# A change to a kernel

A Trainium2 kernel in Tile for eight cores. Each change is traced through the code before it is run; then its result is given, and at the end why.

## The inputs

From the reference program:

~~~python
kernel_name = 'mk_hybrid_d1_jaxref_r8_71bbf6'
~~~

The reference program's inputs, by name, type and shape, before any split over the cores:

~~~text
L0_attn_a_in_features: bfloat16 [8, 512, 128]
L0_attn_a_w_q: bfloat16 [1024, 128]
L0_attn_a_w_k: bfloat16 [1024, 128]
L0_attn_a_w_v: bfloat16 [1024, 128]
L0_attn_a_w_o: bfloat16 [128, 1024]
L0_attn_b_Wq: bfloat16 [16, 128, 64]
L0_attn_b_Wk: bfloat16 [16, 128, 64]
L0_attn_b_Wv: bfloat16 [16, 128, 64]
L0_attn_b_Wo: bfloat16 [1024, 128]
L0_attn_b_gamma: bfloat16 [128]
L0_attn_b_beta: bfloat16 [128]
L0_ffn_Win: bfloat16 [128, 64]
L0_ffn_bin_: bfloat16 [64]
L0_ffn_W1: bfloat16 [64, 16]
L0_ffn_b1: bfloat16 [64, 16]
L0_ffn_W2: bfloat16 [64, 16]
L0_ffn_b2: bfloat16 [64]
L0_ffn_Wout: bfloat16 [64, 128]
L0_ffn_bout: bfloat16 [128]
~~~

## The kernel

This version passes the check below.

~~~python
import heapq
from concourse import bass, mybir
F32 = mybir.dt.float32
BF16 = mybir.dt.bfloat16
ACT = mybir.ActivationFunctionType
ALU = mybir.AluOpType
ENG = mybir.EngineType
AX = mybir.AxisListType.X
def input_shard_spec():
    cores = ("core_a", "core_b", "hbm")
    return {
        "L0_attn_a_in_features": (cores, None, None),
        "L0_attn_b_Wq": (cores, None, None),
        "L0_attn_b_Wk": (cores, None, None),
    }
PE_COL = 0.53
WINDOW = 250
POOL_RSTD = ("l3_2", "l3_3", "y0", "y1", "l4_0", "l4_1")
TUNE = {}
LAT = {"PE": 190, "DVE": 130, "ACT": 150, "POOL": 170, "DMA": 0}
def c_pe(cols, n=1):
    return {"PE": max(cols * PE_COL, 27.0 * n)}
def dve_ps(n):
    return 66 + n / 0.96
def act_ps(n):
    return 51 + 0.833 * n
class Op:
    __slots__ = ("cost", "fn", "reads", "writes", "take", "give", "bias", "deps", "succ", "prio", "eng", "end", "idx", "start", "after", "name", "ready0", "rdy", "rank")
    def __init__(self, name, cost, fn, reads, writes, take, give, bias, ready0):
        self.name, self.cost, self.fn, self.reads, self.writes = name, cost, fn, reads, writes
        self.take, self.give, self.bias, self.ready0 = take, give, bias, ready0
        self.deps, self.succ, self.after = set(), [], set()
class Plan:
    def __init__(self):
        self.ops = []
    def op(self, name, cost, fn, r=(), w=(), take=None, give=None, bias=0.0, ready=0.0):
        o = Op(name, cost, fn, tuple(r), tuple(w), take, give, bias, ready)
        self.ops.append(o)
        return o
    def schedule(self, slots, caps):
        last_w, readers = {}, {}
        for i, o in enumerate(self.ops):
            o.idx = i
            for k in o.reads:
                if k in last_w:
                    o.deps.add(last_w[k])
                readers.setdefault(k, []).append(o)
            for k in o.writes:
                if k in last_w:
                    o.deps.add(last_w[k])
                for q in readers.pop(k, ()):
                    if q is not o:
                        o.deps.add(q)
                last_w[k] = o
            o.deps.discard(o)
            for d in o.deps:
                d.succ.append(o)
        for o in reversed(self.ops):
            c = min(o.cost.values())
            o.prio = c + max([s.prio + 160 for s in o.succ], default=0.0)
            o.rank = o.bias + TUNE.get(o.idx, 0) - o.prio
            o.rdy = None
        free = {kind: [(0.0, s) for s in ids] for kind, ids in slots.items()}
        last_give = {}
        held, place = {}, {}
        count = {}
        tfree = {"PE": 0.0, "DVE": 0.0, "ACT": 0.0, "POOL": 0.0, "DMA": 0.0}
        pend = {o.idx: len(o.deps) for o in self.ops}
        avail = [o for o in self.ops if not o.deps]
        order = []
        left = len(self.ops)
        while left:
            cand = []
            for o in avail:
                base = o.ready0
                slot = None
                if o.take:
                    tag, kind = o.take
                    grp = tag.split(".", 1)[0]
                    cap = caps.get(grp)
                    if not free[kind] or (cap and count.get(grp, 0) >= cap):
                        continue
                    slot = min(free[kind])
                    base = max(base, slot[0])
                if o.rdy is None:
                    o.rdy = [(e, c, max([d.end + (0 if d.eng == e and e in ("PE", "POOL") else LAT[d.eng]) for d in o.deps], default=0.0)) for e, c in o.cost.items()]
                end, t, e, c = min([(max(base, r, tfree[e]) + c, max(base, r, tfree[e]), e, c) for e, c, r in o.rdy])
                cand.append((t, o.rank, o, e, c, slot))
            assert cand, "stuck"
            t0 = min(cand, key=lambda q: (q[0], q[1]))
            t, _, o, e, c, slot = min((q for q in cand if q[3] == t0[3] and q[0] <= t0[0] + max(min(WINDOW, 0.5 * t0[4]), 0.35 * t0[4])), key=lambda q: (q[1], q[0]))
            o.start, o.end, o.eng = t, t + c, e
            tfree[e] = t + c
            if o.take:
                tag, kind = o.take
                free[kind].remove(slot)
                held[tag] = (kind, slot[1])
                place[tag] = slot[1]
                if slot[1] in last_give:
                    o.after.add(last_give[slot[1]])
                g = tag.split(".")[0]
                count[g] = count.get(g, 0) + 1
            if o.give:
                kind, s = held.pop(o.give)
                free[kind].append((o.end + 60, s))
                last_give[s] = o
                count[o.give.split(".")[0]] -= 1
            order.append((t, o, e))
            avail.remove(o)
            left -= 1
            for s in o.succ:
                pend[s.idx] -= 1
                if not pend[s.idx]:
                    avail.append(s)
        return order, place, max(o.end for o in self.ops)
    def emission(self, order):
        queues = {e: [] for e in ("DMA", "ACT", "DVE", "POOL", "PE")}
        n = 0
        for _, o, e in order:
            queues[e].append(o)
            n += 1
        done, pos, out = set(), {e: 0 for e in queues}, []
        while len(out) < n:
            for e, q in queues.items():
                if pos[e] < len(q) and all(d.idx in done for d in q[pos[e]].deps | q[pos[e]].after):
                    o = q[pos[e]]
                    pos[e] += 1
                    done.add(o.idx)
                    out.append(o)
                    break
            else:
                raise AssertionError("no order")
        return out
class Slots:
    def __init__(self):
        self.tiles, self.place = {}, {}
    def __call__(self, tag):
        return self.tiles[self.place[tag]]
def kernel(tc, ins, outs):
    nc = tc.nc
    x_in = ins["L0_attn_a_in_features"]
    out = outs[0]
    plan, ps = Plan(), Slots()
    op = plan.op
    V, A, G, T = nc.vector, nc.scalar, nc.gpsimd, nc.tensor
    with (
        tc.sbuf_pool(name="const", bufs=1) as cp,
        tc.psum_pool(name="ps", bufs=1) as pp,
    ):
        def sb(name, shape, dt=BF16):
            return cp.tile(shape, dt, name=name)
        for i in range(8):
            ps.tiles["M%d" % i] = pp.tile([128, 512], F32, name="psM%d" % i)
        ff = lambda n: ins["L0_ffn_" + n]
        x0 = sb("x0", [128, 4, 128])
        wqa, wka, wva = (sb(n, [128, 8, 128]) for n in ("wqa", "wka", "wva"))
        woa = sb("woa", [128, 1024])
        wqb, wkb = sb("wqb", [128, 2, 64]), sb("wkb", [128, 2, 64])
        win1, w1bc = sb("win1", [128, 64]), sb("w1bc", [128, 1024])
        wout, wout2 = sb("wout", [64, 128]), sb("wout2", [128, 128])
        w2, win0 = sb("w2", [128, 8]), sb("win0", [128, 64])
        w1n, b1n, wbn = (sb(n, [64, 16]) for n in ("w1n", "b1n", "wbn"))
        binc_, binc, b2, bout = sb("binc_", [64, 1]), sb("binc", [64, 1], F32), sb("b2", [64, 1]), sb("bout", [1, 128])
        wvb, wob = sb("wvb", [128, 16, 64]), sb("wob", [128, 8, 128])
        gam, bet = sb("gam", [128, 128]), sb("bet", [128, 128])
        sy, sc = nc.sync.dma_start, nc.scalar.dma_start
        wv3 = lambda n: ins["L0_attn_a_w_" + n][:, :].rearrange("(p c) i -> p c i", p=128)
        hde = lambda n: ins["L0_attn_b_W" + n][:, :, :].rearrange("h d e -> d h e")
        sy(out=x0[:], in_=x_in[0].rearrange("(t p) d -> p t d", p=128))
        sc(out=wqb[:], in_=hde("q"))
        sy(out=wkb[:], in_=hde("k"))
        sc(out=wqa[:], in_=wv3("q"))
        sy(out=wka[:], in_=wv3("k"))
        sc(out=woa[:], in_=ins["L0_attn_a_w_o"][:, :])
        nc.scalar.preload_act_table_set("natural_log_exp_and_others")
        sy(out=w1n[:], in_=ff("W1")[:, :])
        sy(out=b1n[:], in_=ff("b1")[:, :])
        sy(out=binc_[:], in_=ff("bin_")[:].unsqueeze(1))
        sy(out=win1[:], in_=ff("Win")[:, :])
        sy(out=win0[:], in_=ff("Win")[0, :].partition_broadcast(128))
        sy(out=wva[:], in_=wv3("v"))
        sy(out=w1bc[1:128], in_=ff("W1")[:, :].rearrange("m h -> (m h)").partition_broadcast(127))
        ident = sb("ident", [128, 128])
        dummy = sb("dummy", [128, 512])
        epst = sb("epst", [128, 2], F32)
        vb = sb("vb", [128, 4, 132])
        va = sb("va", [128, 4, 16, 65])
        one1, one_col = sb("one1", [1, 128]), sb("one_col", [128, 1])
        V.memset(one_col[:], 1.0)
        V.memset(ident[:], 1.0)
        V.memset(dummy[:], 0.0)
        G.affine_select(ident[:], ident[:], pattern=[[1, 128]], compare_op=ALU.is_equal, fill=0.0, base=0, channel_multiplier=-1)
        tri = sb("tri", [128, 128])
        V.memset(tri[:], 1.0)
        G.affine_select(tri[:], tri[:], pattern=[[1, 128]], compare_op=ALU.is_ge, fill=0.0, base=0, channel_multiplier=-1)
        dup = sb("dup", [64, 64, 2])
        V.tensor_copy(dup[:], ident[0:64, 0:64].unsqueeze(2).to_broadcast([64, 64, 2]))
        mhalf = sb("mhalf", [128, 2], F32)
        G.memset(mhalf[:], -0.5)
        V.memset(epst[:, 0:1], 1e-5)
        V.memset(epst[:, 1:2], 1e-3)
        V.memset(vb[:, :, 128:129], 1.0)
        V.memset(va[:, :, :, 64:65], 1.0)
        V.memset(one1[:], 1.0)
        G.tensor_copy(binc[:], binc_[:])
        G.tensor_scalar(wbn[:], w1n[:], binc[:], None, ALU.mult)
        G.tensor_tensor(wbn[:], wbn[:], b1n[:], ALU.add)
        sy(out=w1bc[0:1, :], in_=wbn[:])
        sy(out=wout[:], in_=ff("Wout")[:, :])
        sy(out=w2[:], in_=ff("W2")[:, :].rearrange("m (k c) -> (m k) c", k=2))
        sy(out=b2[:], in_=ff("b2")[:].unsqueeze(1))
        sy(out=bout[:], in_=ff("bout")[:].unsqueeze(0))
        sy(out=wvb[:], in_=hde("v"))
        sy(out=bet[:], in_=ins["L0_attn_b_beta"][:].partition_broadcast(128))
        sy(out=wob[:], in_=ins["L0_attn_b_Wo"][:, :].rearrange("(c p) d -> p c d", p=128))
        sy(out=gam[:], in_=ins["L0_attn_b_gamma"][:].partition_broadcast(128))
        xnT1, tq = sb("xnT1", [128, 512]), sb("tq", [128, 512])
        x1, x2, x3 = (sb(n, [128, 4, 128], F32) for n in ("x1", "x2", "x3"))
        x4 = sb("x4", [128, 514])
        X4 = [0, 128, 256, 386]
        lsum = sb("lsum", [128, 68], F32)
        xn3 = sb("xn3", [128, 4, 128])
        xnT2, xnT3, xnT4 = (sb(n, [128, 512]) for n in ("xnT2", "xnT3", "xnT4"))
        x2b = sb("x2b", [128, 4, 128], F32)
        ah = sb("ah", [128, 16, 128])
        amat, bmat = sb("amat", [128, 128]), sb("bmat", [128, 128])
        woT = sb("woT", [128, 8, 128])
        w2o, winc = sb("w2o", [128, 8, 128]), sb("winc", [128, 8, 64, 2])
        cb = sb("cb", [128, 128], F32)
        wind = sb("wind", [128, 64])
        w2s, g0 = sb("w2s", [128, 8], F32), sb("g0", [64, 128])
        def cols(t):
            return slice(t * 128, t * 128 + 128)
        def bf(tag, n):
            return ps(tag)[:, 0 : (n + 1) // 2].bitcast(BF16)
        def evac(name, tag, dst, src, n, r, w, bias=0.0, give=True, eng=("DVE", "ACT"), half=False):
            cost = {}
            if "DVE" in eng:
                cost["DVE"] = dve_ps(n / 2 if half else n)
            if "ACT" in eng:
                cost["ACT"] = act_ps(n)
            op(name, cost, lambda e: (V.tensor_copy if e == "DVE" else A.copy)(dst(), src()), r, w, give=tag if give else None, bias=bias)
        def ln(name, x, xk, ts, which=0, bias=0.0, bf_src=False, xn=None, xnT=None, one=False, pool=False):
            n = len(ts)
            st, mv = sb("st_" + name, [128, n, 6], F32), sb("mv_" + name, [128, n, 2], F32)
            lg, rs = sb("lg_" + name, [128, n], F32), sb("rs_" + name, [128, n], F32)
            k = lambda s: s + "_" + name
            for j, t in enumerate(ts):
                op(k("stats"), {"DVE": 202}, lambda e, j=j, t=t: V.bn_stats(st[:, j, :], x[:, t, :]), [xk(t)], [k("st%d" % j)], bias=bias, ready=2850 if bf_src else 0)
                op(k("aggr"), {"DVE": 75}, lambda e, j=j: V.bn_aggr(mv[:, j, :], st[:, j, :]), [k("st%d" % j)], [k("mv%d" % j)], bias=bias)
            mk, eps = [k("mv%d" % j) for j in range(n)], (1e-5, 1e-3)[which]
            if pool:
                def f(e):
                    G.tensor_scalar(lg[:], mv[:, :, 1], eps, None, ALU.add)
                    G.tensor_tensor(rs[:], lg[:], mhalf[:, 0:n], ALU.pow)
                op(k("rs"), {"POOL": 445 + 160 * n}, f, mk, [k("rs")], bias=bias)
            else:
                op(k("ln"), {"ACT": 188}, lambda e: A.activation(lg[:], mv[:, :, 1], ACT.Ln, bias=epst[:, which : which + 1]), mk, [k("lg")], bias=bias)
                op(k("rs"), {"ACT": 95}, lambda e: A.activation(rs[:], lg[:], ACT.Exp, scale=-0.5), [k("lg")], [k("rs")], bias=bias)
            if xnT is None:
                return mv, rs
            first = 0
            if xn is None:
                xn, first = sb("xn_" + name, [128, n, 128]), ts[0]
            f0 = 0
            if one:
                f0 = 1
                for t in ts:
                    G.memset(xn[:, t - first, 0:1], 1.0)
            tag = "mm." + k("pt")
            for j, t in enumerate(ts):
                op(k("xn"), {"DVE": 225} if bf_src else {"DVE": 257, "POOL": 760}, lambda e, j=j, t=t: (G if e == "POOL" else V).tensor_scalar(xn[:, t - first, f0:], x[:, t, f0:], mv[:, j, 0:1], rs[:, j : j + 1], ALU.subtract, ALU.mult),
                   [xk(t), k("mv%d" % j), k("rs")], [k("xn%d" % t)], bias=bias)
            for j, t in enumerate(ts):
                op(k("tr"), c_pe(128), lambda e, j=j, t=t: T.transpose(bf(tag, n * 128)[:, cols(j)], xn[:, t - first, :], ident[:]), [k("xn%d" % t)] + [k("pt0")] * (j > 0), [k("pt%d" % j)], take=(tag, "M") if j == 0 else None, bias=bias)
            evac(k("xnT"), tag, lambda: xnT[:, ts[0] * 128 : (ts[-1] + 1) * 128], lambda: bf(tag, n * 128), n * 128, [k("pt%d" % j) for j in range(n)], [k("xnT%d" % t) for t in ts], bias=bias, half=True)
        SAFE = 76.0
        ones_f = sb("ones_f", [128, 128], F32)
        G.memset(ones_f[:], 1.0)
        def gate(name, a, ak, scale, gt, value, bias):
            C, D, acc = sb("C_" + name, [128, 128]), sb("D_" + name, [128, 128]), sb("acc_" + name, [128, 1], F32)
            k = lambda q: q + "_g" + name
            tags = ["mm." + k(q) for q in ("pc", "pd", "pe")]
            op(k("pc"), c_pe(128), lambda e: T.matmul(ps(tags[0])[:, :128], lhsT=a, rhs=a, start=True, stop=True), [ak], [k("pc")], take=(tags[0], "M"), bias=bias)
            evac(k("C"), tags[0], lambda: C[:], lambda: ps(tags[0])[:, :128], 128, [k("pc")], [k("C")], bias=bias)
            op(k("pd"), c_pe(128), lambda e: T.matmul(ps(tags[1])[:, :128], lhsT=C[:], rhs=C[:], start=True, stop=True), [k("C")], [k("pd")], take=(tags[1], "M"), bias=bias)
            op(k("acc"), {"ACT": 250}, lambda e: A.activation(D[:], ps(tags[1])[:, :128], ACT.Square, accum_out=acc[:]), [k("pd")], [k("acc")], give=tags[1], bias=bias)
            op(k("pe"), {"PE": 130}, lambda e: T.matmul(ps(tags[2])[:, 0:1], lhsT=ones_f[:], rhs=acc[:], start=True, stop=True), [k("acc")], [k("pe")], take=(tags[2], "M"), bias=bias)
            op(k("gate"), {"DVE": 70}, lambda e: V.tensor_scalar(gt, ps(tags[2])[:, 0:1], (SAFE / (128.0 * scale)) ** 8, value, ALU.is_le, ALU.mult), [k("pe")], [k("gate")], give=tags[2], bias=bias)
            return k("gate")
        gates = sb("gates", [128, 3], F32)
        def fold_a():
            def f(e):
                for c in range(8):
                    T.matmul(ps("mm.pa")[:, :128], lhsT=wqa[:, c, :], rhs=wka[:, c, :], start=c == 0, stop=c == 7)
            op("pa", c_pe(1024), f, [], ["pa"], take=("mm.pa", "M"), ready=4900)
            evac("amat", "mm.pa", lambda: amat[:], lambda: ps("mm.pa")[:, :128], 128, ["pa"], ["amat"])
            gate("a", amat[:], "amat", 1.0 / 32.0, gates[:, 0:1], 1.0 / 32.0, 0.0)
        def fold_v():
            wov = woa[:].rearrange("o (p c) -> o p c", c=8)
            def f(e):
                for c in range(8):
                    T.transpose(bf("mm.pw", 1024)[:, cols(c)], wov[:, :, c], ident[:])
            op("pw", c_pe(1024), f, [], ["pw"], take=("mm.pw", "M"), ready=6100)
            evac("woT", "mm.pw", lambda: woT[:].rearrange("p c j -> p (c j)"), lambda: bf("mm.pw", 1024), 1024, ["pw"], ["woT"], half=True)
            def f2(e):
                for c in range(8):
                    T.matmul(ps("mm.pb")[:, :128], lhsT=wva[:, c, :], rhs=woT[:, c, :], start=c == 0, stop=c == 7)
            op("pb", c_pe(1024), f2, ["woT"], ["pb"], take=("mm.pb", "M"), ready=6500)
            evac("bmat", "mm.pb", lambda: bmat[:], lambda: ps("mm.pb")[:, :128], 128, ["pb"], ["bmat"])
        ahm, ahg = sb("ahm", [128, 2, 128]), sb("ahg", [128, 2, 128])
        def fold_b(bias):
            for src, nme in ((wqb, "wqT"), (wkb, "wkT")):
                dst = sb(nme, [128, 128])
                tag = "mm." + nme
                op("tr_" + nme, c_pe(128), lambda e, tag=tag, src=src: T.transpose(bf(tag, 128), src[:].rearrange("p h e -> p (h e)"), ident[:]), [], ["p" + nme], take=(tag, "M"), bias=bias, ready=3400)
                evac(nme, tag, lambda dst=dst: dst[:], lambda tag=tag: bf(tag, 128), 128, ["p" + nme], [nme], bias=bias, half=True)
                if nme == "wqT":
                    wqT = dst
                else:
                    wkT = dst
            for h in range(2):
                r = slice(64 * h, 64 * h + 64)
                tag = "mm.pah%d" % h
                op("pah", c_pe(128), lambda e, r=r, tag=tag: T.matmul(ps(tag)[:, :128], lhsT=wqT[r, :], rhs=wkT[r, :], start=True, stop=True), ["wqT", "wkT"], ["pah%d" % h], take=(tag, "M"), bias=bias)
                evac("ahm", tag, lambda h=h: ahm[:, h, :], lambda tag=tag: ps(tag)[:, :128], 128, ["pah%d" % h], ["ahm%d" % h], bias=bias)
                gk = gate("b%d" % h, ahm[:, h, :], "ahm%d" % h, 0.125, gates[:, 1 + h : 2 + h], 1.0, bias)
                op("ahg", {"DVE": 170, "ACT": 300}, lambda e, h=h: V.tensor_scalar(ahg[:, h, :], ahm[:, h, :], gates[:, 1 + h : 2 + h], None, ALU.mult) if e == "DVE" else A.mul(ahg[:, h, :], ahm[:, h, :], gates[:, 1 + h : 2 + h]), ["ahm%d" % h, gk], ["ahg%d" % h], bias=bias)
            def f(e):
                with tc.collective(replica_groups=[list(range(8))], shared_outs=[ah[:]], sems=1) as cc:
                    (recv,) = cc.sems
                    cc.remote_dma_broadcast_einops(ah[:].rearrange("p (r h) j -> p r (h j)", r=8), ahg[:].rearrange("p h j -> p (h j)"), remote_sem=recv, repeat="R p f -> S p R f")
                    cc.wait_inc(recv, 16, acquire=[ah[:]])
            op("send_ah", {"POOL": 500}, f, ["ahg0", "ahg1"], ["ahs"], bias=bias)
            op("recv_ah", {"DMA": 2300}, lambda e: None, ["ahs"], ["ah"], bias=bias)
        def ffn_weights(bias):
            rd = 9000
            op("wind", {"DVE": 100}, lambda e: V.tensor_tensor(wind[:], win1[:], win0[:], ALU.subtract), [], ["wind"], bias=bias, ready=6500)
            op("wind0", {"DVE": 80}, lambda e: V.memset(wind[0:1, :], 1.0), ["wind"], ["wind"], bias=bias)
            for i in range(2):
                ms = slice(32 * i, 32 * i + 32)
                op("winc", {"DVE": 600, "POOL": 1230}, lambda e, i=i, ms=ms: (V if e == "DVE" else G).tensor_tensor(winc[:, :, ms, :], wind[:, ms].unsqueeze(1).unsqueeze(3).to_broadcast([128, 8, 32, 2]), w1bc[:, 512 * i : 512 * i + 512].rearrange("p (m k c) -> p c m k", k=2, c=8), ALU.mult), ["wind"], ["winc%d" % i], bias=bias, ready=9700)
            op("w2s", {"DVE": 70}, lambda e: V.tensor_copy(w2s[:], w2[:]), [], ["w2s"], bias=bias, ready=10200)
            op("pwo", c_pe(128), lambda e: T.matmul(ps("mm.pwo")[:, :128], lhsT=dup[:].rearrange("p m k -> p (m k)"), rhs=wout[:], start=True, stop=True), [], ["pwo"], take=("mm.pwo", "M"), bias=bias, ready=9700)
            evac("wout2", "mm.pwo", lambda: wout2[:], lambda: ps("mm.pwo")[:, :128], 128, ["pwo"], ["wout2"], bias=bias)
            op("w2o", {"POOL": 1850}, lambda e: (V if e == "DVE" else G).tensor_tensor(w2o[:], wout2[:].unsqueeze(1).to_broadcast([128, 8, 128]), w2s[:].unsqueeze(2).to_broadcast([128, 8, 128]), ALU.mult), ["w2s", "wout2"], ["w2o"], bias=bias)
            op("g0", {"DVE": 135}, lambda e: V.tensor_scalar(g0[:], b2[:].to_broadcast([64, 128]), 1.0, None, ALU.mult), [], ["g0"], bias=bias, ready=10400)
            def f(e):
                T.matmul(ps("mm.pcb")[:, :128], lhsT=g0[:], rhs=wout[:], start=True, stop=False)
                T.matmul(ps("mm.pcb")[:, :128], lhsT=one1[:], rhs=bout[:], start=False, stop=True)
            op("pcb", c_pe(256), f, ["g0"], ["pcb"], take=("mm.pcb", "M"), bias=bias)
            evac("cb", "mm.pcb", lambda: cb[:], lambda: ps("mm.pcb")[:, :128], 128, ["pcb"], ["cb"], bias=bias)
        xcs = [sb("xc%d" % t, [128, 128], F32) for t in range(4)]
        hs = [sb("h%d" % t, [128, 8, 128]) for t in range(4)]
        def ffn(name, x, xk, xnT, xnk, t, dst, dk, bias=0.0):
            k = lambda s: s + "_" + name
            xc, h = xcs[t], hs[t]
            op(k("xc"), {"POOL": 409}, lambda e: G.tensor_tensor(xc[:], x[:, t, :], cb[:], ALU.add), [xk, "cb"], [k("xc")], bias=bias + 600)
            tu = ["mm." + k("u%d" % i) for i in range(2)]
            def fu(e, i):
                for c in range(4 * i, 4 * i + 4):
                    T.matmul(ps(tu[i])[:, cols(c - 4 * i)], lhsT=winc[:, c].rearrange("p m k -> p (m k)"), rhs=xnT[:, cols(t)], start=True, stop=True)
            def f2(e):
                for c in range(8):
                    T.matmul(ps("mm." + k("pf"))[:, :128], lhsT=h[:, c, :], rhs=w2o[:, c, :], start=c == 0, stop=c == 7)
            hv = lambda c0, c1: h[:, c0:c1, :].rearrange("p c q -> p (c q)")
            op(k("u0"), c_pe(512), lambda e: fu(e, 0), [xnk, "winc0", "winc1"], [k("u0")], take=(tu[0], "M"), bias=bias)
            op(k("u1"), c_pe(512), lambda e: fu(e, 1), [xnk, "winc0", "winc1"], [k("u1")], take=(tu[1], "M"), bias=bias)
            def relu(i):
                def f(e):
                    if e == "DVE":
                        V.tensor_scalar(hv(4 * i, 4 * i + 4), ps(tu[i])[:], 0.0, None, ALU.max)
                    else:
                        A.activation(hv(4 * i, 4 * i + 4), ps(tu[i])[:], ACT.Relu)
                op(k("h%d" % i), {"DVE": 598, "ACT": 478}, f, [k("u%d" % i)], [k("h%d" % i)], give=tu[i], bias=bias)
            relu(0)
            relu(1)
            op(k("pf"), c_pe(1024), f2, [k("h0"), k("h1"), "w2o"], [k("pf")], take=("mm." + k("pf"), "M"), bias=bias)
            op(k("dst"), {"DVE": 200}, lambda e: V.tensor_tensor(dst, ps("mm." + k("pf"))[:, :128], xc[:], ALU.add), [k("pf"), k("xc")], [dk], give="mm." + k("pf"), bias=bias)
        def proj_a(ts):
            n = len(ts)
            cs = slice(ts[0] * 128, (ts[-1] + 1) * 128)
            xk = ["xnT%d_l1_%d" % (t, ts[0]) for t in ts]
            q, v = "mm.ptq%d" % ts[0], "mm.pvb%d" % ts[0]
            op("ptq", c_pe(n * 128), lambda e: T.matmul(ps(q)[:, : n * 128], lhsT=amat[:], rhs=xnT1[:, cs], start=True, stop=True), xk + ["amat"], [q], take=(q, "M"))
            evac("tq", q, lambda: tq[:, cs], lambda: ps(q)[:, : n * 128], n * 128, [q], ["tq%d" % t for t in ts])
            def f(e):
                for j, t in enumerate(ts):
                    T.matmul(ps(v)[:, cols(j)], lhsT=xnT1[:, cols(t)], rhs=bmat[:], start=True, stop=True)
            op("pvb", c_pe(n * 128), f, xk + ["bmat"], [v], take=(v, "M"))
            evac("vb", v, lambda: vb[:, ts[0] : ts[0] + n, 0:128], lambda: ps(v)[:, : n * 128].rearrange("p (t j) -> p t j", j=128), n * 128, [v], ["vb%d" % t for t in ts])
        def attn_a(t, bias):
            w = (t + 1) * 128
            ts_, tp = "S.a%d" % t, "pv.a%d" % t
            pe = sb("pea_%d" % t, [128, 4, 128])
            l1 = ["xnT%d_l1_%d" % (kt, 2 * (kt // 2)) for kt in range(t + 1)]
            def f(e):
                for kt in range(t + 1):
                    T.matmul(ps(ts_)[:, cols(kt)], lhsT=xnT1[:, cols(kt)], rhs=tq[:, cols(t)], start=True, stop=True)
            def f2(e):
                for kt in range(t + 1):
                    T.matmul(ps(tp)[:, 0:129], lhsT=pe[:, kt, :], rhs=vb[:, kt, 0:129], start=kt == 0, stop=kt == t)
            k = lambda s: "%sa%d" % (s, t)
            op(k("s"), c_pe(w), f, l1 + ["tq%d" % t], [k("s")], take=(ts_, "M"), bias=bias)
            op(k("exp"), {"ACT": act_ps(w) + 93}, lambda e: A.activation(pe[:, 0 : t + 1, :].rearrange("p a q -> p (a q)"), ps(ts_)[:, :w], ACT.Exp, scale=gates[:, 0:1]), [k("s"), "gate_ga"], [k("pe")], give=ts_, bias=bias)
            op(k("mask"), {"POOL": 238, "DVE": 140}, lambda e: G.affine_select(pe[:, t, :], pe[:, t, :], pattern=[[1, 128]], compare_op=ALU.is_ge, fill=0.0, base=0, channel_multiplier=-1) if e == "POOL" else V.tensor_tensor(pe[:, t, :], pe[:, t, :], tri[:], ALU.mult), [k("pe")], [k("pe")], bias=bias)
            op(k("pv"), c_pe((t + 1) * 129), f2, [k("pe")] + ["vb%d" % kt for kt in range(t + 1)], [k("pv")], take=(tp, "M"), bias=bias)
            op(k("rcp"), {"DVE": 71}, lambda e: V.reciprocal(lsum[:, 64 + t : 65 + t], ps(tp)[:, 128:129]), [k("pv")], [k("rcp")], bias=bias)
            op(k("x1"), {"DVE": 263}, lambda e: V.scalar_tensor_tensor(x1[:, t, :], ps(tp)[:, 0:128], lsum[:, 64 + t : 65 + t], x0[:, t, :], ALU.mult, ALU.add), [k("rcp")], ["x1_%d" % t], give=tp, bias=bias)
        thb = [sb("th%d" % t, [128, 16, 128]) for t in range(4)]
        pexps = [sb("pexp%d" % t, [128, 4 * (t + 1), 512]) for t in range(4)]
        ctxs = [sb("ctx%d" % t, [128, 16, 64]) for t in range(4)]
        def proj_b(t, bias):
            xk = "xnT%d_l3_%d" % (t, t)
            op("x2b%d" % t, {"POOL": 381}, lambda e: G.tensor_tensor(x2b[:, t, :], x2[:, t, :], bet[:], ALU.add), ["x2_%d" % t], ["x2b%d" % t], bias=bias + 6000)
            th = thb[t]
            for q4 in range(4):
                tag = "mm.th%d_%d" % (t, q4)
                def f(e, q4=q4, tag=tag):
                    for c in range(4):
                        T.matmul(ps(tag)[:, cols(c)], lhsT=ah[:, q4 * 4 + c, :], rhs=xnT3[:, cols(t)], start=True, stop=True)
                op("pth", c_pe(512), f, [xk, "ah"], [tag], take=(tag, "M"), bias=bias)
                evac("th", tag, lambda q4=q4: th[:, q4 * 4 : q4 * 4 + 4, :].rearrange("p h q -> p (h q)"), lambda tag=tag: ps(tag)[:], 512, [tag], ["th%d_%d" % (t, q4)], bias=bias)
            for hf in range(2):
                tag = "mm.va%d_%d" % (t, hf)
                op("pva", c_pe(512), lambda e, hf=hf, tag=tag: T.matmul(ps(tag)[:], lhsT=xnT3[:, cols(t)], rhs=wvb[:, hf * 8 : hf * 8 + 8, :].rearrange("p h e -> p (h e)"), start=True, stop=True), [xk], [tag], take=(tag, "M"), bias=bias)
                evac("va", tag, lambda hf=hf: va[:, t, hf * 8 : hf * 8 + 8, 0:64], lambda tag=tag: ps(tag)[:].rearrange("p (h e) -> p h e", e=64), 512, [tag], ["va%d_%d" % (t, hf)], bias=bias)
        PVG = [(0, 6), (6, 12), (12, 16)]
        def attn_b(t, bias):
            th = thb[t]
            blocks = [(q4, kt) for q4 in range(4) for kt in range(t, -1, -1)]
            pexp = pexps[t]
            loc = {}
            for i, (q4, kt) in enumerate(blocks):
                tag, pk = "S.b%d_%d" % (t, i), "p%d_%d_%d" % (t, q4, kt)
                loc[(q4, kt)] = i
                op("s" + tag, c_pe(512), lambda e, q4=q4, kt=kt, tag=tag: T.matmul(ps(tag)[:], lhsT=xnT3[:, cols(kt)], rhs=th[:, q4 * 4 : q4 * 4 + 4, :].rearrange("p h q -> p (h q)"), start=True, stop=True),
                   ["th%d_%d" % (t, q4), "xnT%d_l3_%d" % (kt, kt)], [tag], take=(tag, "M"), bias=bias)
                op("e" + tag, {"ACT": 478}, lambda e, i=i, tag=tag: A.activation(pexp[:, i, :], ps(tag)[:], ACT.Exp, scale=0.125), [tag], [pk], give=tag, bias=bias)
                if kt == t:
                    def m(e, i=i):
                        dg = pexp[:, i, :].rearrange("p (h q) -> p h q", q=128)
                        if e == "DVE":
                            V.tensor_tensor(dg, dg, tri[:].unsqueeze(1).to_broadcast([128, 4, 128]), ALU.mult)
                            return
                        G.affine_select(dg, dg, pattern=[[0, 4], [1, 128]], compare_op=ALU.is_ge, fill=0.0, base=0, channel_multiplier=-1)
                    op("m" + tag, {"POOL": 579, "DVE": 340}, m, [pk], [pk], bias=bias)
            ctx, ctxT = ctxs[t], sb("ctxT%d" % t, [128, 8, 128])
            tpy = "py.%d" % t
            k = lambda s, i="": "%s%d_b%s" % (s, t, i)
            for gi, (h0, h1) in enumerate(PVG):
                n = h1 - h0
                tag = "pv.b%d_%d" % (t, gi)
                def f(e, h0=h0, h1=h1, tag=tag):
                    for h in range(h0, h1):
                        for kt in range(t + 1):
                            T.matmul(ps(tag)[:, (h - h0) * 65 : (h - h0) * 65 + 65], lhsT=pexp[:, loc[(h // 4, kt)], (h % 4) * 128 : (h % 4) * 128 + 128], rhs=va[:, kt, h, :], start=kt == 0, stop=kt == t)
                q4s = sorted({h // 4 for h in range(h0, h1)})
                hfs = sorted({h // 8 for h in range(h0, h1)})
                op("pv" + tag, c_pe(n * (t + 1) * 65, n * (t + 1)), f, ["p%d_%d_%d" % (t, q4, kt) for q4 in q4s for kt in range(t + 1)] + ["va%d_%d" % (kt, hf) for hf in hfs for kt in range(t + 1)], [k("pv", gi)], take=(tag, "M"), bias=bias)
                pv3 = lambda n=n, tag=tag: ps(tag)[:, 0 : n * 65].rearrange("p (h e) -> p h e", e=65)
                rl = lsum[:, t * 16 + h0 : t * 16 + h1]
                op("rc" + tag, {"DVE": 96}, lambda e, rl=rl, pv3=pv3: V.reciprocal(rl, pv3()[:, :, 64]), [k("pv", gi)], [k("rl", gi)], bias=bias)
                op("cx" + tag, {"DVE": dve_ps(n * 64)}, lambda e, rl=rl, pv3=pv3, h0=h0, h1=h1, n=n: V.tensor_tensor(ctx[:, h0:h1, :], pv3()[:, :, 0:64], rl.unsqueeze(2).to_broadcast([128, n, 64]), ALU.mult), [k("rl", gi)], [k("cx", gi)], give=tag, bias=bias)
                c0, c1 = h0 // 2, h1 // 2
                tt = "mm.ct%d_%d" % (t, gi)
                def f3(e, c0=c0, c1=c1, tt=tt):
                    for c in range(c0, c1):
                        T.transpose(bf(tt, 512)[:, cols(c - c0)], ctx[:, 2 * c : 2 * c + 2, :].rearrange("p h e -> p (h e)"), ident[:])
                op("tr" + tt, c_pe((c1 - c0) * 128), f3, [k("cx", gi)], [tt], take=(tt, "M"), bias=bias)
                evac("ctxT", tt, lambda c0=c0, c1=c1: ctxT[:, c0:c1, :].rearrange("p c q -> p (c q)"), lambda c0=c0, c1=c1, tt=tt: bf(tt, 512)[:, : (c1 - c0) * 128], (c1 - c0) * 128, [tt], [k("ctxT", gi)], bias=bias, half=True)
                def f4(e, c0=c0, c1=c1):
                    for c in range(c0, c1):
                        T.matmul(ps("mm." + tpy)[:, :128], lhsT=ctxT[:, c, :], rhs=wob[:, c, :], start=c == 0, stop=c == 7)
                op("py%d" % t, c_pe((c1 - c0) * 128), f4, [k("ctxT", gi)], [tpy], take=("mm." + tpy, "M") if gi == 0 else None, bias=bias)
            y = sb("y%d" % t, [128, 1, 128], F32)
            op("y%d" % t, {"DVE": 202}, lambda e: V.tensor_tensor(y[:, 0, :], ps("mm." + tpy)[:, :128], xn3[:, t, :], ALU.add), [tpy, "xn%d_l3_%d" % (t, t)], [k("y")], give="mm." + tpy, bias=bias)
            nm = "y%d" % t
            mv, rs = ln(nm, y, lambda _: k("y"), [0], which=1, bias=bias, pool=nm in POOL_RSTD)
            yg = sb("yg%d" % t, [128, 128], F32)
            op("yg%d" % t, {"DVE": 263}, lambda e: V.scalar_tensor_tensor(yg[:], y[:, 0, :], mv[:, 0, 0:1], gam[:], ALU.subtract, ALU.mult), [k("y"), "mv0_" + nm], [k("yg")], bias=bias)
            op("x3%d" % t, {"DVE": 263}, lambda e: V.scalar_tensor_tensor(x3[:, t, :], yg[:], rs[:, 0:1], x2b[:, t, :], ALU.mult, ALU.add), [k("yg"), "rs_" + nm, "x2b%d" % t], ["x3_%d" % t], bias=bias)
        every = {}
        def send(t0, w, ev=None):
            if ev is None:
                ev = sb("every%d" % t0, [128, 8, w])[:]
            with tc.collective(replica_groups=[list(range(8))], shared_outs=[ev], sems=1) as cc:
                (recv,) = cc.sems
                cc.remote_dma_broadcast_einops(ev, x4[:, X4[t0] : X4[t0] + w], remote_sem=recv, repeat="R p f -> S p R f")
                cc.wait_inc(recv, 16, acquire=[ev])
            return ev
        def store(ev, t, c0):
            sy(out=out[:, t * 128 : t * 128 + 128, :].rearrange("b p d -> p b d"), in_=ev[:, :, c0 : c0 + 128])
        def gather(t0, n, extra=(), bias=0.0):
            def f(e):
                every[t0] = send(t0, n * 128 + 2 * len(extra))
                for j in range(n):
                    store(every[t0], t0 + j, 128 * j)
            op("gather%d" % t0, {"POOL": 500}, f, ["x4_%d" % t for t in range(t0, t0 + n)] + list(extra), ["every%d" % t0], bias=bias)
        ok1, ok2 = sb("ok1", [128, 68], F32), sb("ok2", [128, 68], F32)
        ok3, okc, gmin = sb("ok3", [128, 1]), sb("okc", [128, 1], F32), sb("gmin", [128, 1], F32)
        flag = sb("flag", [1, 1], mybir.dt.int32)
        def check_sums():
            keys = ["rcpa%d" % t for t in range(4)] + ["rl%d_b%d" % (t, gi) for t in range(4) for gi in range(3)]
            op("ok1", {"DVE": 140}, lambda e: V.tensor_scalar(ok1[:], lsum[:], 1e-30, None, ALU.is_ge), keys, ["ok1"], bias=8000)
            op("ok2", {"DVE": 140}, lambda e: V.scalar_tensor_tensor(ok2[:], lsum[:], 1e24, ok1[:], ALU.is_le, ALU.mult), ["ok1"], ["ok2"], bias=8000)
            op("ok3", {"DVE": 140}, lambda e: V.tensor_reduce(okc[:], ok2[:], axis=AX, op=ALU.min), ["ok2"], ["ok3"], bias=8000)
            op("ok3g", {"DVE": 70}, lambda e: V.tensor_reduce(gmin[:], gates[:], axis=AX, op=ALU.min), ["gate_ga", "gate_gb0", "gate_gb1"], ["gmin"], bias=8000)
            op("ok3h", {"DVE": 70}, lambda e: V.scalar_tensor_tensor(okc[:], gmin[:], 0.0, okc[:], ALU.is_gt, ALU.mult), ["ok3", "gmin"], ["ok3"], bias=8000)
            op("ok4", {"DVE": 70}, lambda e: V.tensor_copy(x4[:, 384:386], okc[:].to_broadcast([128, 2])), ["ok3"], ["ok"], bias=8000)
        def read_flag():
            V.tensor_reduce(ok3[:], every[2][:, :, 128], axis=AX, op=ALU.min)
            T.matmul(ps.tiles["M0"][0:1, 0:1], lhsT=ok3[:], rhs=one_col[:], start=True, stop=True)
            V.tensor_scalar(flag[:], ps.tiles["M0"][0:1, 0:1], 127.5, None, ALU.is_lt)
            return nc.values_load(flag[0:1, 0:1], min_val=0, max_val=1, skip_runtime_bounds_check_because="the result of a comparison is 0 or 1")
        def exact():
            with tc.collective(replica_groups=[list(range(8))], shared_outs=[ah[:]], sems=1) as cc:
                (recv,) = cc.sems
                cc.remote_dma_broadcast_einops(ah[:].rearrange("p (r h) j -> p r (h j)", r=8), ahm[:].rearrange("p h j -> p (h j)"), remote_sem=recv, repeat="R p f -> S p R f")
                cc.wait_inc(recv, 16, acquire=[ah[:]])
            M = [ps.tiles["M%d" % i] for i in range(8)]
            fb = lambda name, shape, dt=BF16: sb("fb_" + name, shape, dt)
            mask, sm = fb("mask", [128, 896], F32), fb("sm", [128, 512], F32)
            big = pexps[3][:].rearrange("p a q -> p (a q)")
            P, PT, again = big[:, 0:512], big[:, 512:1024].rearrange("p (a q) -> p a q", q=128), big[:, 1024 : 1024 + 8 * 514].rearrange("p (r w) -> p r w", r=8)
            mx, rl = fb("mx", [128, 1], F32), fb("rl", [128, 1], F32)
            st, mv, lg, rs = fb("st", [128, 6], F32), fb("mv", [128, 2], F32), fb("lg", [128, 1], F32), fb("rs", [128, 1], F32)
            xn, xn1, xT, h, xc = fb("xn", [128, 128]), fb("xn1", [128, 128]), fb("xT", [128, 128]), hs[0], fb("xc", [128, 128], F32)
            y1, y2, y3, y4, yb = (fb(n, [128, 128], F32) for n in ("y1", "y2", "y3", "y4", "yb"))
            th, ctx, ctxT, yo = thb[0], ctxs[0], ctxs[1][:].rearrange("p h e -> p (h e)").rearrange("p (c q) -> p c q", q=128), fb("yo", [128, 4, 128])
            V.memset(xnT3[:], 0.0)
            V.memset(va[:, :, :, 0:64], 0.0)
            V.memset(xn1[:, 0:1], 1.0)
            G.memset(mask[:], 0.0)
            G.affine_select(mask[:], mask[:], pattern=[[-1, 896]], compare_op=ALU.is_ge, fill=-3e38, base=384, channel_multiplier=1)
            def norm(x, which):
                V.bn_stats(st[:], x)
                V.bn_aggr(mv[:], st[:])
                A.activation(lg[:], mv[:, 1:2], ACT.Ln, bias=epst[:, which : which + 1])
                A.activation(rs[:], lg[:], ACT.Exp, scale=-0.5)
            def norm_T(x, dst, out_T, f0=0):
                norm(x, 0)
                V.tensor_scalar(dst[:, f0:], x[:, f0:], mv[:, 0:1], rs[:], ALU.subtract, ALU.mult)
                T.transpose(M[7][:, 0:64].bitcast(BF16), dst[:], ident[:])
                V.tensor_copy(out_T, M[7][:, 0:64].bitcast(BF16))
            def softmax(scale, t, v):
                V.scalar_tensor_tensor(sm[:], M[0][:], scale, mask[:, bass.ds(t * -128 + 384, 512)], ALU.mult, ALU.add)
                V.tensor_reduce(mx[:], sm[:], axis=AX, op=ALU.max)
                V.tensor_scalar(mx[:], mx[:], -1.0, None, ALU.mult)
                A.activation(P, sm[:], ACT.Exp, bias=mx[:])
                for kt in range(4):
                    T.transpose(M[1][:, 0:256].bitcast(BF16)[:, cols(kt)], P[:, cols(kt)], ident[:])
                V.tensor_copy(big[:, 512:1024], M[1][:, 0:256].bitcast(BF16))
                w = v(0).free_size()
                for kt in range(4):
                    T.matmul(M[2][:, 0:w], lhsT=PT[:, kt, :], rhs=v(kt), start=kt == 0, stop=kt == 3)
                V.reciprocal(rl[:], M[2][:, w - 1 : w])
            def ff2(x, dst):
                norm_T(x, xn1, xT[:], 1)
                for c in range(8):
                    T.matmul(M[3 + c // 4][:, cols(c % 4)], lhsT=winc[:, c].rearrange("p m k -> p (m k)"), rhs=xT[:], start=True, stop=True)
                for i in range(2):
                    A.activation(h[:, 4 * i : 4 * i + 4, :].rearrange("p c q -> p (c q)"), M[3 + i][:], ACT.Relu)
                for c in range(8):
                    T.matmul(M[5][:, :128], lhsT=h[:, c, :], rhs=w2o[:, c, :], start=c == 0, stop=c == 7)
                V.tensor_tensor(xc[:], x, cb[:], ALU.add)
                V.tensor_tensor(dst, M[5][:, :128], xc[:], ALU.add)
            with tc.For_i(0, 4) as t:
                tcol = bass.ds(t * 128, 128)
                one = lambda ap: ap.rearrange("p o d -> p (o d)")
                T.matmul(M[0][:], lhsT=tq[:, tcol], rhs=xnT1[:], start=True, stop=True)
                softmax(1.0 / 32.0, t, lambda kt: vb[:, kt, 0:129])
                V.scalar_tensor_tensor(y1[:], M[2][:, 0:128], rl[:], one(x0[:, bass.ds(t, 1), :]), ALU.mult, ALU.add)
                ff2(y1[:], y2[:])
                norm_T(y2[:], xn, xT[:])
                V.tensor_copy(xnT3[:, tcol], xT[:])
                V.tensor_tensor(yb[:], y2[:], bet[:], ALU.add)
                for q4 in range(4):
                    for c in range(4):
                        T.matmul(M[3 + q4 % 2][:, cols(c)], lhsT=ah[:, 4 * q4 + c, :], rhs=xT[:], start=True, stop=True)
                    A.copy(th[:, 4 * q4 : 4 * q4 + 4, :].rearrange("p h q -> p (h q)"), M[3 + q4 % 2][:])
                for hf in range(2):
                    T.matmul(M[5 + hf][:], lhsT=xT[:], rhs=wvb[:, 8 * hf : 8 * hf + 8, :].rearrange("p h e -> p (h e)"), start=True, stop=True)
                    V.tensor_copy(va[:, bass.ds(t, 1), 8 * hf : 8 * hf + 8, 0:64].rearrange("p o h e -> p (o h) e"), M[5 + hf][:].rearrange("p (h e) -> p h e", e=64))
                with tc.For_i(0, 16) as hd:
                    T.matmul(M[0][:], lhsT=one(th[:, bass.ds(hd, 1), :]), rhs=xnT3[:], start=True, stop=True)
                    softmax(0.125, t, lambda kt: one(va[:, kt, bass.ds(hd, 1), :]))
                    V.tensor_scalar(one(ctx[:, bass.ds(hd, 1), :]), M[2][:, 0:64], rl[:], None, ALU.mult)
                for c in range(8):
                    T.transpose(M[6][:].bitcast(BF16)[:, cols(c)], ctx[:, 2 * c : 2 * c + 2, :].rearrange("p h e -> p (h e)"), ident[:])
                V.tensor_copy(ctxs[1][:].rearrange("p h e -> p (h e)"), M[6][:].bitcast(BF16))
                for c in range(8):
                    T.matmul(M[5][:, :128], lhsT=ctxT[:, c, :], rhs=wob[:, c, :], start=c == 0, stop=c == 7)
                V.tensor_tensor(y3[:], M[5][:, :128], xn[:], ALU.add)
                norm(y3[:], 1)
                V.scalar_tensor_tensor(y4[:], y3[:], mv[:, 0:1], gam[:], ALU.subtract, ALU.mult)
                V.scalar_tensor_tensor(y4[:], y4[:], rs[:], yb[:], ALU.mult, ALU.add)
                ff2(y4[:], one(yo[:, bass.ds(t, 1), :]))
            for t in range(4):
                V.tensor_copy(x4[:, X4[t] : X4[t] + 128], yo[:, t, :])
            send(0, 514, again)
            for t in range(4):
                store(again, t, X4[t])
        def warm(n, ready, w=512, r=()):
            for i in range(n):
                tag = "warm.%d_%d" % (ready, i)
                op("warm", {"PE": w / 1.2 if ready < 4000 else w / 1.95}, lambda e, tag=tag: T.matmul(ps(tag)[:, :w], lhsT=dummy[:, :128], rhs=dummy[:, :w], start=True, stop=True), r, [tag], take=(tag, "M"), give=tag, bias=1e9, ready=0 if r else ready)
        warm(7, 880)
        for i in range(12):
            warm(1, 5500 + 900 * i)
        TB = 3000.0
        ln("l1_0", x0, lambda t: "x0", [0, 1], bf_src=True, xnT=xnT1)
        ln("l1_2", x0, lambda t: "x0", [2, 3], bf_src=True, xnT=xnT1, bias=6000)
        fold_a()
        fold_v()
        proj_a([0, 1])
        proj_a([2, 3])
        ffn_weights(0.0)
        fold_b(0.0)
        for t in range(4):
            bz = t * TB
            attn_a(t, bz)
            ln("l2_%d" % t, x1, lambda t: "x1_%d" % t, [t], bias=bz, xnT=xnT2, one=True, pool="l2_%d" % t in POOL_RSTD)
            ffn("f1_%d" % t, x1, "x1_%d" % t, xnT2, "xnT%d_l2_%d" % (t, t), t, x2[:, t, :], "x2_%d" % t, bias=bz)
            ln("l3_%d" % t, x2, lambda t: "x2_%d" % t, [t], bias=bz, xn=xn3, xnT=xnT3, pool="l3_%d" % t in POOL_RSTD)
            proj_b(t, bz)
            attn_b(t, bz)
            ln("l4_%d" % t, x3, lambda t: "x3_%d" % t, [t], bias=bz, xnT=xnT4, one=True, pool="l4_%d" % t in POOL_RSTD)
            ffn("f2_%d" % t, x3, "x3_%d" % t, xnT4, "xnT%d_l4_%d" % (t, t), t, x4[:, X4[t] : X4[t] + 128], "x4_%d" % t, bias=bz)
        for i, key in enumerate(["y3_b", "mv0_y3", "rs_y3", "x3_3", "mv0_l4_3", "rs_l4_3", "xnT3_l4_3", "h0_f2_3"]):
            warm(1 if i == 6 else 2, 50000 + i, r=[key])
        gather(0, 2)
        check_sums()
        gather(2, 1, ["ok"])
        gather(3, 1)
        order, place, span = plan.schedule({"M": ["M%d" % i for i in range(8)]}, {"S": 4, "pv": 2, "warm": 1})
        ps.place = place
        with tc.manual_schedule(engines={ENG.PE, ENG.DVE, ENG.Activation, ENG.Pool}):
            for o in plan.emission(order):
                o.fn(o.eng)
        bad = read_flag()
        with tc.If(bad > 0):
            exact()
~~~

## The check

Each version is built for the chip and then run in the instruction-level simulator with its race detector on. The run must end, and the outputs must be finite and agree with the reference within bounds. A version can fail by a data race, a semaphore race, a deadlock, NaN or inf, wrong values, a read of memory that it has not written, or a refusal by the build. The simulator fills memory that was never written with NaN and refuses most reads of bytes that still belong to an earlier tile. Tile gives a tile its slot at its first write; tiles of one tag take their slots in the order in which the code first writes them, while other ready work may be reordered; a deadlock over slots is found when the kernel is built.

## Change 1, to the kernel above

~~~diff
--- before.py
+++ after.py
@@ -15,7 +15,9 @@
     }
 PE_COL = 0.53
 WINDOW = 250
+POOL_H = 574
 POOL_RSTD = ("l3_2", "l3_3", "y0", "y1", "l4_0", "l4_1")
+POOL_CHUNKS = {"f1_2": 4, "f1_3": 8, "f2_0": 8, "f2_1": 8, "f2_2": 4}
 TUNE = {}
 LAT = {"PE": 190, "DVE": 130, "ACT": 150, "POOL": 170, "DMA": 0}
 def c_pe(cols, n=1):
@@ -159,6 +161,9 @@
         win1, w1bc = sb("win1", [128, 64]), sb("w1bc", [128, 1024])
         wout, wout2 = sb("wout", [64, 128]), sb("wout2", [128, 128])
         w2, win0 = sb("w2", [128, 8]), sb("win0", [128, 64])
+        w1p, b1p, binrow = sb("w1p", [128, 8]), sb("b1p", [128, 8]), sb("binrow", [1, 64])
+        wins, w1s, nb1, wb = sb("wins", [128, 64, 2]), sb("w1s", [128, 8], F32), sb("nb1", [128, 8], F32), sb("wb", [128, 8], F32)
+        gs, gK, cbs = sb("gs", [128, 2], F32), sb("gK", [128, 2, 128]), sb("cbs", [128, 2, 128], F32)
         w1n, b1n, wbn = (sb(n, [64, 16]) for n in ("w1n", "b1n", "wbn"))
         binc_, binc, b2, bout = sb("binc_", [64, 1]), sb("binc", [64, 1], F32), sb("b2", [64, 1]), sb("bout", [1, 128])
         wvb, wob = sb("wvb", [128, 16, 64]), sb("wob", [128, 8, 128])
@@ -207,6 +212,9 @@
         G.tensor_tensor(wbn[:], wbn[:], b1n[:], ALU.add)
         sy(out=w1bc[0:1, :], in_=wbn[:])
         sy(out=wout[:], in_=ff("Wout")[:, :])
+        for tl, nm in ((w1p, "W1"), (b1p, "b1")):
+            sy(out=tl[:], in_=ff(nm)[:, :].rearrange("m (k c) -> (m k) c", k=2))
+        sy(out=binrow[:], in_=ff("bin_")[:].unsqueeze(0))
         sy(out=w2[:], in_=ff("W2")[:, :].rearrange("m (k c) -> (m k) c", k=2))
         sy(out=b2[:], in_=ff("b2")[:].unsqueeze(1))
         sy(out=bout[:], in_=ff("bout")[:].unsqueeze(0))
@@ -253,7 +261,7 @@
                 def f(e):
                     G.tensor_scalar(lg[:], mv[:, :, 1], eps, None, ALU.add)
                     G.tensor_tensor(rs[:], lg[:], mhalf[:, 0:n], ALU.pow)
-                op(k("rs"), {"POOL": 445 + 160 * n}, f, mk, [k("rs")], bias=bias)
+                op(k("rs"), {"POOL": 620 + 160 * n}, f, mk, [k("rs")], bias=bias)
             else:
                 op(k("ln"), {"ACT": 188}, lambda e: A.activation(lg[:], mv[:, :, 1], ACT.Ln, bias=epst[:, which : which + 1]), mk, [k("lg")], bias=bias)
                 op(k("rs"), {"ACT": 95}, lambda e: A.activation(rs[:], lg[:], ACT.Exp, scale=-0.5), [k("lg")], [k("rs")], bias=bias)
@@ -344,6 +352,26 @@
             op("pwo", c_pe(128), lambda e: T.matmul(ps("mm.pwo")[:, :128], lhsT=dup[:].rearrange("p m k -> p (m k)"), rhs=wout[:], start=True, stop=True), [], ["pwo"], take=("mm.pwo", "M"), bias=bias, ready=9700)
             evac("wout2", "mm.pwo", lambda: wout2[:], lambda: ps("mm.pwo")[:, :128], 128, ["pwo"], ["wout2"], bias=bias)
             op("w2o", {"POOL": 1850}, lambda e: (V if e == "DVE" else G).tensor_tensor(w2o[:], wout2[:].unsqueeze(1).to_broadcast([128, 8, 128]), w2s[:].unsqueeze(2).to_broadcast([128, 8, 128]), ALU.mult), ["w2s", "wout2"], ["w2o"], bias=bias)
+            def f(e):
+                G.tensor_copy(wins[:], wind[:].unsqueeze(2).to_broadcast([128, 64, 2]))
+                G.tensor_copy(wins[0:1], binrow[:].unsqueeze(2).to_broadcast([1, 64, 2]))
+                G.tensor_copy(w1s[:], w1p[:])
+                G.tensor_scalar(nb1[:], b1p[:], -1.0, None, ALU.mult)
+                G.tensor_tensor(wb[:], w2[:], b1p[:], ALU.mult)
+            op("wins", {"POOL": 900}, f, ["wind"], ["wins"], bias=bias + 2000, ready=10300)
+            def f(e):
+                V.tensor_reduce(gs[:, 0:1], wb[:, 4:8], axis=AX, op=ALU.add)
+                V.tensor_reduce(gs[:, 1:2], wb[:], axis=AX, op=ALU.add)
+                V.tensor_copy(gK[:], gs[:].unsqueeze(2).to_broadcast([128, 2, 128]))
+            op("gK", {"DVE": 500}, f, ["wins"], ["gK"], bias=bias + 6000)
+            def f(e):
+                for i in range(2):
+                    o = ps("mm.pcb2")[:, cols(i)]
+                    T.matmul(o, lhsT=gK[:, i, :], rhs=wout2[:], start=True, stop=False)
+                    T.matmul(o, lhsT=g0[:], rhs=wout[:], start=False, stop=False)
+                    T.matmul(o, lhsT=one1[:], rhs=bout[:], start=False, stop=True)
+            op("pcb2", c_pe(768), f, ["g0", "gK", "wout2"], ["pcb2"], take=("mm.pcb2", "M"), bias=bias + 6000)
+            evac("cbs", "mm.pcb2", lambda: cbs[:].rearrange("p i d -> p (i d)"), lambda: ps("mm.pcb2")[:, :256], 256, ["pcb2"], ["cbs"], bias=bias + 6000)
             op("g0", {"DVE": 135}, lambda e: V.tensor_scalar(g0[:], b2[:].to_broadcast([64, 128]), 1.0, None, ALU.mult), [], ["g0"], bias=bias, ready=10400)
             def f(e):
                 T.matmul(ps("mm.pcb")[:, :128], lhsT=g0[:], rhs=wout[:], start=True, stop=False)
@@ -351,11 +379,14 @@
             op("pcb", c_pe(256), f, ["g0"], ["pcb"], take=("mm.pcb", "M"), bias=bias)
             evac("cb", "mm.pcb", lambda: cb[:], lambda: ps("mm.pcb")[:, :128], 128, ["pcb"], ["cb"], bias=bias)
         xcs = [sb("xc%d" % t, [128, 128], F32) for t in range(4)]
+        ss = [sb("s%d" % t, [128, 128]) for t in range(4)]
         hs = [sb("h%d" % t, [128, 8, 128]) for t in range(4)]
         def ffn(name, x, xk, xnT, xnk, t, dst, dk, bias=0.0):
             k = lambda s: s + "_" + name
             xc, h = xcs[t], hs[t]
-            op(k("xc"), {"POOL": 409}, lambda e: G.tensor_tensor(xc[:], x[:, t, :], cb[:], ALU.add), [xk, "cb"], [k("xc")], bias=bias + 600)
+            np_ = POOL_CHUNKS.get(name, 0)
+            cc = cbs[:, np_ // 4 - 1, :] if np_ else cb[:]
+            op(k("xc"), {"POOL": 409, "DVE": 200}, lambda e: (G if e == "POOL" else V).tensor_tensor(xc[:], x[:, t, :], cc, ALU.add), [xk, "cbs" if np_ else "cb"], [k("xc")], bias=bias + 600)
             tu = ["mm." + k("u%d" % i) for i in range(2)]
             def fu(e, i):
                 for c in range(4 * i, 4 * i + 4):
@@ -364,8 +395,6 @@
                 for c in range(8):
                     T.matmul(ps("mm." + k("pf"))[:, :128], lhsT=h[:, c, :], rhs=w2o[:, c, :], start=c == 0, stop=c == 7)
             hv = lambda c0, c1: h[:, c0:c1, :].rearrange("p c q -> p (c q)")
-            op(k("u0"), c_pe(512), lambda e: fu(e, 0), [xnk, "winc0", "winc1"], [k("u0")], take=(tu[0], "M"), bias=bias)
-            op(k("u1"), c_pe(512), lambda e: fu(e, 1), [xnk, "winc0", "winc1"], [k("u1")], take=(tu[1], "M"), bias=bias)
             def relu(i):
                 def f(e):
                     if e == "DVE":
@@ -373,9 +402,18 @@
                     else:
                         A.activation(hv(4 * i, 4 * i + 4), ps(tu[i])[:], ACT.Relu)
                 op(k("h%d" % i), {"DVE": 598, "ACT": 478}, f, [k("u%d" % i)], [k("h%d" % i)], give=tu[i], bias=bias)
-            relu(0)
-            relu(1)
-            op(k("pf"), c_pe(1024), f2, [k("h0"), k("h1"), "w2o"], [k("pf")], take=("mm." + k("pf"), "M"), bias=bias)
+            for i in range(2 - np_ // 4):
+                op(k("u%d" % i), c_pe(512), lambda e, i=i: fu(e, i), [xnk, "winc0", "winc1"], [k("u%d" % i)], take=(tu[i], "M"), bias=bias)
+                relu(i)
+            hk = [k("h%d" % i) for i in range(2 - np_ // 4)]
+            if np_:
+                sv, tg = ss[t], "mm." + k("s")
+                op(k("s"), c_pe(128), lambda e: T.matmul(ps(tg)[:, :128], lhsT=wins[:].rearrange("p m k -> p (m k)"), rhs=xnT[:, cols(t)], start=True, stop=True), [xnk, "wins"], [k("s")], take=(tg, "M"), bias=bias)
+                evac(k("sv"), tg, lambda: sv[:], lambda: ps(tg)[:, :128], 128, [k("s")], [k("sv")], bias=bias)
+                for c in range(8 - np_, 8):
+                    op(k("hp%d" % c), {"POOL": POOL_H, "DVE": 225}, lambda e, c=c: (G if e == "POOL" else V).tensor_scalar(h[:, c, :], sv[:], w1s[:, c : c + 1], nb1[:, c : c + 1], ALU.mult, ALU.max), [k("sv"), "wins"], [k("hp%d" % c)], bias=bias)
+                    hk.append(k("hp%d" % c))
+            op(k("pf"), c_pe(1024), f2, hk + ["w2o"], [k("pf")], take=("mm." + k("pf"), "M"), bias=bias)
             op(k("dst"), {"DVE": 200}, lambda e: V.tensor_tensor(dst, ps("mm." + k("pf"))[:, :128], xc[:], ALU.add), [k("pf"), k("xc")], [dk], give="mm." + k("pf"), bias=bias)
         def proj_a(ts):
             n = len(ts)
~~~

### Trace

1. Hunks in order.
   - Constants: `POOL_H`, and `POOL_CHUNKS`, which names five ffn calls.
   - New SBUF tiles `w1p, b1p, binrow, wins, w1s, nb1, wb, gs, gK, cbs`.
   - Three new sync-queue loads into `w1p`, `b1p`, `binrow`.
   - The cost of the POOL form of `rs` rises from 445 to 620 + 160n.
   - `ffn_weights` gains ops `wins`, `gK`, `pcb2` (slot tag `mm.pcb2`) and `cbs`, placed between `w2o` and the `g0` op.
   - `ss` tiles, the choice of `cc`, and a DVE option for `xc`.
   - In `ffn`, the `u`/`relu` pairs shrink to `2 - np_ // 4`; ops `s`, `sv` and `hp%d` fill the other chunks; `pf` reads `hk`.

2. Algebra of the new chunks. The old path multiplies `wind` by W1 with row 0 holding `wbn`, giving u = w1·(win·x + bin) + b1, then relu. The new path takes s from `wins`, whose row 0 is `binrow`, so s = win·x + bin. `ALU.mult, ALU.max` with `w1s` and `nb1` gives max(w1·s, -b1), which is relu(u) - b1. The missing b1·w2 is to be restored through `gK` and `wout2`. For 4 chunks (c = 4..7), `wb[:, 4:8]` goes to `gs[:, 0:1]` and index 4//4-1 = 0. For 8 chunks, all of `wb` goes to index 1. Partition m·2+k agrees between "m (k c) -> (m k) c" and "p (m k)". The values are intended correctly.

3. Do the loads and `wins` have writers before readers? `w1p`, `b1p` and `binrow` are traced before the plan is emitted, as is `w2`. `wins` reads key `"wind"`, whose last writer in the list is `wind0`, so `wind[0:1]` is already 1.0; `G.tensor_copy(wins[0:1], ...)` then replaces row 0. All operands are SBUF, so GpSimd touches no PSUM. Those bytes are written by name before their first read.

4. `gK`: it depends on `"wins"`, which wrote `wb`; `wb` is F32 and each reduce writes one column of `gs`, then the copy fills `gK[:]` [128, 2, 128]. The `wout2` key is written by an `evac` already in the list. These two inputs of `pcb2` are ordered properly.

5. Is `g0` ready for `pcb2`? Its body holds `T.matmul(o, lhsT=g0[:], rhs=wout[:], start=False, stop=False)` and its reads are `["g0", "gK", "wout2"]`. The plan makes edges by list position: `for k in o.reads: if k in last_w: o.deps.add(last_w[k])`. The op that writes the key, `op("g0", {"DVE": 135}, ...)`, is a context line after the inserted block, so it is appended after `pcb2` and after `evac("cbs", ...)`. When `schedule` reaches `pcb2`, `last_w` has no `"g0"`. No dependency is added, and `readers["g0"]` becomes [pcb2].

6. Next the walk reaches `g0`, with writes `["g0"]`. The line `for q in readers.pop(k, ()): if q is not o: o.deps.add(q)` adds `pcb2` to the dependencies of `g0`. The edge is reversed: the writer waits for the reader. `emission` respects `d.idx in done for d in q[pos[e]].deps`, so on every placement `pcb2` is emitted before `g0`. Neither `ready=10400` nor the bias can turn that round.

7. Could another line fill `g0` earlier? `g0` is created by `w2s, g0 = sb("w2s", ...), sb("g0", [64, 128])`. Its only write is `V.tensor_scalar(g0[:], b2[:].to_broadcast([64, 128]), ...)` in the op `g0`. No memset or DMA names it, and `ffn_weights(0.0)` is called once. So the matmul in `pcb2` is traced, and issued, with a stationary operand that has no earlier write. Tile derives its waits from accesses in trace order, so it sees a read followed by a write and makes the write wait. No race arises; the read simply finds unwritten memory.

8. Does the reversed edge close a cycle? `pcb2` needs `gK` ← `wins` ← `wind0` and `wout2` ← `pwo`. None needs `g0`. `g0` then follows `pcb2`, and `pcb` and `cb` follow `g0`. The graph is acyclic, so `assert cand, "stuck"` and `raise AssertionError("no order")` are not reached through it.

9. What would the read carry onward? `g0` unwritten is NaN under the simulator's fill. It would go to bank columns 0..255 of `mm.pcb2`, then `cbs`, `xc` of `f1_2`, `f1_3`, `f2_0`, `f2_1` and `f2_2`, and the outputs. The read itself comes before any NaN in a result.

10. Accumulation in `pcb2`: i = 0 uses columns 0..127 with start on the first of three, i = 1 columns 128..255 in the same bank. By the Trainium skill's PSUM page the second start clears the bank's written bits but not its data; group 0 has already issued its last matmul, and matmuls complete in program order, so its sum stays.

11. The ffn chunks: for `f2_0`, np_ = 8, range(0) makes no `u` op, and c = 0..7 give eight `hp` keys. For `f1_2`, np_ = 4, `u0`/`h0` cover chunks 0..3 and `hp4..hp7` the rest. `f2` reads all eight chunks and `hk` has 5 keys or 8. `evac(k("sv"), ...)` gives back `mm.s_*`, and `pcb2` is given back by the `cbs` evac. The slots balance.

12. Space: the largest additions are `ss` 4·256 = 1024 bytes, `cbs` 1024, `gK` 512 and `wins` 256 per partition, with the rest small. Growth is about 3 KiB, against a total estimated near 170 KiB and 208 KiB usable. No refusal is indicated.

13. Weighing: the fault in steps 5 to 7 is certain on every schedule, since the plan's own edge puts `g0` after `pcb2`. It is a read of never-written SBUF by TensorE; NaN in the outputs is only its consequence. The forecast is a failure by that read, with NaN the nearest alternative name if the fill is what gets reported.

Verdict before the run: it reads memory that it has not written, or goes out of bounds (chance of passing: 3 in 100).

### Result

The version read memory that it had not written, or went out of bounds.

~~~text
concourse.bass_interp.WorkerFailure: Worker process crashed during simulation: 1 (exit code 1), 2 (exit code 1), 3 (exit code 1), 4 (exit code 1), 7 (exit code 1), 8 (exit code 1)
Worker 1 raised RuntimeError: Attempt to read data for sbuf tensor g0_215 (id: 71) accessed memory that's uninitialized
(The other workers' errors are in this exception's `raised`, and on stderr.)
~~~

## Trying a fix

Steps 5 to 7 found this fault. The printed error, raised by Worker 1, names `g0_215` (id 71): it is the tile `g0`, which the second matmul of `pcb2` reads as `lhsT=g0[:]`. The op `g0` has to be listed before its reader.

~~~diff
--- before.py
+++ after.py
@@ -371,7 +371,7 @@
                     T.matmul(o, lhsT=g0[:], rhs=wout[:], start=False, stop=False)
                     T.matmul(o, lhsT=one1[:], rhs=bout[:], start=False, stop=True)
+            op("g0", {"DVE": 135}, lambda e: V.tensor_scalar(g0[:], b2[:].to_broadcast([64, 128]), 1.0, None, ALU.mult), [], ["g0"], bias=bias, ready=10400)
             op("pcb2", c_pe(768), f, ["g0", "gK", "wout2"], ["pcb2"], take=("mm.pcb2", "M"), bias=bias + 6000)
             evac("cbs", "mm.pcb2", lambda: cbs[:].rearrange("p i d -> p (i d)"), lambda: ps("mm.pcb2")[:, :256], 256, ["pcb2"], ["cbs"], bias=bias + 6000)
-            op("g0", {"DVE": 135}, lambda e: V.tensor_scalar(g0[:], b2[:].to_broadcast([64, 128]), 1.0, None, ALU.mult), [], ["g0"], bias=bias, ready=10400)
             def f(e):
                 T.matmul(ps("mm.pcb")[:, :128], lhsT=g0[:], rhs=wout[:], start=True, stop=False)
~~~

With `g0` listed first, `last_w` holds its key, so both `pcb2` and `pcb` depend on the write and none precedes it. The body `f` is still the one defined just above. No tile or slot is added, and the graph stays acyclic. The remaining risk is a fault that the early stop hid, such as bf16 rounding of the shifted relu; the algebra and the other keys agree, so a pass is likely. Chance of passing: 90 in 100.

The patched version passed the check.

The pass confirms that listing `g0` before `pcb2` is enough, and that the early stop hid no second fault that the check catches; the patched version was not run on a chip. The patch cures the fault: the one edge between the two ops now runs from writer to reader. It gives up no part of the change. Listing the `pcb2` op and the `cbs` evac after `evac("cb", ...)` should also mend it (not run), provided that the `def f` of `pcb2` moves with them; left behind, it would be replaced by the `def f` of `pcb`.

## Why change 1 failed

The rule that decides the case is in the kernel's `schedule`: a read depends on the last writer listed before it, and a writer on every reader listed since the previous write. Between two ops that name the same key, at least one as a write, list position thus fixes the order of emission, whatever `ready` and `bias` say; ops with no such path between them may be emitted in another order than the list's. Before the change the `g0` op stood directly before `pcb`, its only reader, so the write was listed before the read.

A chip would be harmed too (not run): `pcb2` would multiply whatever bytes `g0` holds into `cbs`, and from there into five ffn results.

The trace in hindsight. The forecast before the first run was right. Steps 5 to 7 decided it, and they hold. Step 12's growth of roughly 3 KiB holds on a recount of the new tiles. The message settles that the read itself is what gets reported, where step 13 had left NaN open as the alternative name. The trace named no second fault, and the patched version showed none.

To carry over. When an op is added to a plan that derives its dependencies from list position, check for each key it reads that the writing op is appended earlier; a writer appended later is made to wait for the reader.
